# A change to a kernel

A Trainium2 kernel in Tile for eight cores. Each change is traced through the code before it is run; then its result is given, and at the end why.

## The inputs

From the reference program:

~~~python
kernel_name = 'mk_seq_postln_d1_jaxref_r8_af33ec'
_drawn_inputs = setup_float32
def setup_float32(seed: int=0):
    np.random.seed(seed)
    _w = jnp.asarray
    def _L0_attn_setup():
        import jax, jax.numpy as jnp
        import numpy as np
        B, S, D = (4, 512, 128)
        key = jax.random.key(0)
        ks = jax.random.split(key, 7)
        scale = 1.0 / np.sqrt(D)
        return {'x': jax.random.normal(ks[0], (B, S, D), dtype=jnp.float32), 'W_in': jax.random.normal(ks[1], (D, D), dtype=jnp.float32) * scale, 'W_select': jax.random.normal(ks[2], (D, D), dtype=jnp.float32) * scale, 'W_gate': jax.random.normal(ks[3], (D, D), dtype=jnp.float32) * scale, 'W_out': jax.random.normal(ks[4], (D, D), dtype=jnp.float32) * scale, 'W_delta': jax.random.normal(ks[5], (D, D), dtype=jnp.float32) * scale, 'log_a': jax.random.normal(ks[6], (D,), dtype=jnp.float32) * 0.1}
    _L0_attn_in = _L0_attn_setup()
    def _L0_ffn_setup():
        import jax, jax.numpy as jnp
        import numpy as np
        TOPK = 8
        BN_EPS = 1e-05
        key = jax.random.key(0)
        ks = jax.random.split(key, 5)
        b, n, d = (2, 128, 128)
        h, nk, kd = (8, 32, 128)
        ne = nk * nk
        scale = 0.02
        return {'inputs': jax.random.normal(ks[0], (b, n, d), jnp.float32), 'gamma': jnp.ones((d,), jnp.float32), 'beta': jnp.zeros((d,), jnp.float32), 'w_q': jax.random.normal(ks[1], (2 * h * kd, d), jnp.float32) * scale, 'keys': jax.random.normal(ks[2], (h, nk, 2, kd), jnp.float32) * scale, 'key_in': jax.random.normal(ks[3], (ne, d), jnp.float32) * scale, 'key_out': jax.random.normal(ks[4], (ne, d), jnp.float32) * scale}
    _L0_ffn_in = _L0_ffn_setup()
    _d = {'L0_attn_x': _L0_attn_in['x'], 'L0_attn_W_in': _L0_attn_in['W_in'], 'L0_attn_W_select': _L0_attn_in['W_select'], 'L0_attn_W_gate': _L0_attn_in['W_gate'], 'L0_attn_W_out': _L0_attn_in['W_out'], 'L0_attn_W_delta': _L0_attn_in['W_delta'], 'L0_attn_log_a': _L0_attn_in['log_a'], 'L0_ffn_gamma': _L0_ffn_in['gamma'], 'L0_ffn_beta': _L0_ffn_in['beta'], 'L0_ffn_w_q': _L0_ffn_in['w_q'], 'L0_ffn_keys': _L0_ffn_in['keys'], 'L0_ffn_key_in': _L0_ffn_in['key_in'], 'L0_ffn_key_out': _L0_ffn_in['key_out']}
    _x0 = _d['L0_attn_x']
    _d['L0_attn_x'] = jax.random.normal(jax.random.fold_in(jax.random.key(0), 1), (4, 1024, 128), dtype=_x0.dtype)
    del _x0
    return _d
def setup_float32(seed=0):
    import zlib
    import numpy as np
    out = dict(_drawn_inputs(seed))
    spreads = {'L0_ffn_gamma': (1.0, 0.6), 'L0_ffn_beta': (0.0, 0.8)}
    factors = {'L0_attn_log_a': 7.388,
     'L0_ffn_w_q': 8.0,
     'L0_ffn_keys': 8.0,
     'L0_ffn_key_in': 8.0,
     'L0_ffn_key_out': 8.0}
    for name, (base, spread) in spreads.items():
        noise = np.random.default_rng([zlib.crc32(name.encode()), seed]).standard_normal(out[name].shape)
        drawn = base * np.exp(spread * noise) if base else spread * noise
        out[name] = jnp.asarray(drawn.astype(out[name].dtype))
    for name, factor in factors.items():
        out[name] = (out[name] * factor).astype(out[name].dtype)
    return out
def setup_inputs():
    return {k: jnp.asarray(v).astype(jnp.bfloat16) for k, v in setup_float32(0).items()}
~~~

## The kernel

This version passes the check below.

~~~python
from concourse import mybir
import concourse.bass as bass
from concourse.masks import make_identity
ALU = mybir.AluOpType
AF = mybir.ActivationFunctionType
AX = mybir.AxisListType
f32 = mybir.dt.float32
bf = mybir.dt.bfloat16
GROUP = [list(range(8))]
SLACK = 2.0**-20
def input_shard_spec():
    return {"L0_attn_x": (("core_a", "core_b"), None, None)}
def kernel(tc, ins, outs):
    nc = tc.nc
    V, A, G_, PE, SP = nc.vector, nc.scalar, nc.gpsimd, nc.tensor, nc.sync
    def after(late, early):
        tc.add_manual_dep(
            late.ins,
            early.ins.name,
            mybir.DependencyInfo(mybir.DependencyClass.NoSync, mybir.DependencyReason.DATA),
            reason="activation table order",
        )
    with tc.sbuf_pool(name="c", bufs=1) as P, tc.sbuf_pool(name="w", bufs=4) as W2, tc.psum_pool(
        name="ps", bufs=4
    ) as PS:
        def T(shape, dt, name):
            return P.tile(shape, dt, name=name)
        def bank(shape, dt, name):
            return PS.tile(shape, dt, name=name, tag="b")
        def bank2(shape, dt, name):
            return PS.tile(shape, dt, name=name, tag="c", bufs=2)
        A.preload_act_table(AF.Softplus)
        x_sb = T([128, 8, 128], bf, "x_sb")
        w_sb = T([128, 5, 128], bf, "w_sb")
        xv = ins["L0_attn_x"][0].rearrange("(n p) d -> p n d", p=128)
        def ldw(q, i, n):
            q.dma_start(out=w_sb[:, i], in_=ins["L0_attn_" + n][:, :])
        SP.dma_start(out=x_sb[:, 0:4], in_=xv[:, 0:4])
        ldw(A, 0, "W_delta")
        SP.dma_start(out=x_sb[:, 4:8], in_=xv[:, 4:8])
        ldw(A, 1, "W_in")
        ldw(SP, 2, "W_select")
        ldw(SP, 3, "W_gate")
        ldw(SP, 4, "W_out")
        loga = T([128, 1], bf, "loga")
        gam = T([128, 1], bf, "gam")
        bet = T([128, 1], bf, "bet")
        SP.dma_start(out=loga[:], in_=ins["L0_attn_log_a"].rearrange("(p o) -> p o", o=1))
        keys_sb = T([128, 4, 128], bf, "keys_sb")
        SP.dma_start(
            out=keys_sb[:],
            in_=ins["L0_ffn_keys"].rearrange("h k p e -> (h k p) e").rearrange("(n r) e -> r n e", r=128),
        )
        wq_sb = T([128, 16, 128], bf, "wq_sb")
        SP.dma_start(out=wq_sb[:], in_=ins["L0_ffn_w_q"].rearrange("(n e) d -> e n d", e=128))
        kin_sb = T([128, 8, 128], bf, "kin_sb")
        SP.dma_start(out=kin_sb[:], in_=ins["L0_ffn_key_in"].rearrange("(n e) d -> e n d", e=128))
        SP.dma_start(out=gam[:], in_=ins["L0_ffn_gamma"].rearrange("(p o) -> p o", o=1))
        SP.dma_start(out=bet[:], in_=ins["L0_ffn_beta"].rearrange("(p o) -> p o", o=1))
        KO = T([128, 32, 128], bf, "KO")
        for q in range(4):
            SP.dma_start(
                out=KO[32 * q : 32 * q + 32], in_=ins["L0_ffn_key_out"].rearrange("(x y) d -> x y d", y=32)
            )
        idb = T([128, 128], bf, "idb")
        idf = T([128, 128], f32, "idf")
        make_identity(nc, idb[:])
        make_identity(nc, idf[:])
        mhalf = T([128, 4], f32, "mhalf")
        V.memset(mhalf[:], -0.5)
        half = V.partition_id() & 1
        xT = T([128, 1024], bf, "xT")
        wT = T([128, 5, 128], bf, "wT")
        for c in range(2):
            ps = bank([128, 512], bf, "ps_x")
            for i in range(4):
                PE.transpose(ps[:, i * 128 : i * 128 + 128], x_sb[:, c * 4 + i], idb[:])
            V.tensor_copy(xT[:, c * 512 : c * 512 + 512], ps[:])
            ps = bank([128, 3, 128], bf, "ps_w")
            if c == 0:
                for i in range(2):
                    PE.transpose(ps[:, i], w_sb[:, i], idb[:])
                V.tensor_copy(wT[:, 0:2], ps[:, 0:2])
            else:
                for i in range(3):
                    PE.transpose(ps[:, i], w_sb[:, 2 + i], idb[:])
                V.tensor_copy(wT[:, 2:4], ps[:, 0:2])
                V.tensor_scalar(wT[:, 4], ps[:, 2], 0.25, None, op0=ALU.mult)
        xoT = T([128, 512], bf, "xoT")
        na = T([128, 1], f32, "na")
        sp_ = T([128, 1024], f32, "sp_")
        dec = T([128, 1024], f32, "dec")
        ti = T([128, 1024], f32, "ti")
        ts_ = T([128, 1024], f32, "ts_")
        u2 = T([128, 1024], f32, "u2")
        st = T([128, 1024], f32, "st")
        tg = T([128, 512], f32, "tg")
        def proj(i, c):
            ps = bank2([128, 2, 512], f32, "ps_p") if i == 0 else bank([128, 512], f32, "ps_p1")
            o = ps[:, c] if i == 0 else ps[:]
            PE.matmul(o, wT[:, i], xT[:, c * 512 : c * 512 + 512], start=True, stop=True)
            return o
        C = [slice(0, 512), slice(512, 1024)]
        sps = []
        for c in range(2):
            sps.append(A.activation(sp_[:, C[c]], proj(0, c), AF.Softplus))
            V.tensor_scalar(sp_[:, C[c]], sp_[:, C[c]], 1e-4, None, op0=ALU.max)
        V.tensor_copy(xoT[:], xT[:, bass.ds(half * 512, 512)])
        k = A.activation(na[:], loga[:], AF.Tanh, scale=0.5)
        after(k, sps[1])
        V.tensor_scalar(na[:], na[:], 1.0, -0.5, op0=ALU.add, op1=ALU.mult)
        for c in range(2):
            k = A.activation(ti[:, C[c]], proj(1, c), AF.Tanh)
            after(k, sps[1])
            k = A.activation(ts_[:, C[c]], proj(2, c), AF.Tanh, scale=0.5)
            after(k, sps[1])
            if c == 1:
                psg = bank2([128, 512], f32, "psg")
                PE.matmul(psg[:], wT[:, 3], xoT[:], start=True, stop=True)
                A.activation(tg[:], psg[:], AF.Tanh, scale=0.5)
            V.scalar_tensor_tensor(u2[:, C[c]], ts_[:, C[c]], 1.0, ti[:, C[c]], op0=ALU.add, op1=ALU.mult)
            k = A.activation(dec[:, C[c]], sp_[:, C[c]], AF.Exp, scale=na[:])
            after(k, sps[1])
            V.tensor_tensor_scan(
                out=st[:, C[c]],
                data0=dec[:, C[c]],
                data1=u2[:, C[c]],
                initial=0.0 if c == 0 else st[:, 511:512],
                op0=ALU.mult,
                op1=ALU.add,
            )
        oT = T([128, 512], bf, "oT")
        V.scalar_tensor_tensor(
            oT[:], tg[:], 1.0, st[:, bass.ds(half * 512, 512)], op0=ALU.add, op1=ALU.mult
        )
        psy = bank2([128, 4, 128], f32, "psy")
        xln = T([128, 4, 128], f32, "xln")
        s1 = T([128, 4, 6], f32, "s1")
        a1 = T([128, 4, 2], f32, "a1")
        r1 = T([128, 4], f32, "r1")
        for i in range(4):
            tk = slice(i * 128, i * 128 + 128)
            PE.matmul(psy[:, i], oT[:, tk], wT[:, 4], start=True, stop=False)
            PE.matmul(psy[:, i], xoT[:, tk], idb[:], start=False, stop=True)
        for i in range(4):
            V.bn_stats(s1[:, i], psy[:, i])
            V.bn_aggr(a1[:, i], s1[:, i])
        V.tensor_scalar(r1[:], a1[:, :, 1], 1e-5, None, op0=ALU.add)
        G_.tensor_tensor(r1[:], r1[:], mhalf[:], op=ALU.pow)
        nm = T([128, 4], f32, "nm")
        V.scalar_tensor_tensor(nm[:], a1[:, :, 0], -1.0, r1[:], op0=ALU.mult, op1=ALU.mult)
        for i in range(4):
            if i % 2 == 0:
                V.tensor_scalar(
                    xln[:, i], psy[:, i], a1[:, i, 0:1], r1[:, i : i + 1], op0=ALU.subtract, op1=ALU.mult
                )
            else:
                A.activation(xln[:, i], psy[:, i], AF.Identity, bias=nm[:, i : i + 1], scale=r1[:, i : i + 1])
        psx = bank2([128, 512], f32, "psx")
        for i in range(4):
            PE.transpose(psx[:, i * 128 : i * 128 + 128], xln[:, i], idf[:])
        s2 = T([128, 6], f32, "s2")
        s2g = T([128, 8, 6], f32, "s2g")
        V.bn_stats(s2[:], psx[:])
        with tc.collective(replica_groups=GROUP, shared_outs=[s2g[:]], sems=1) as cc:
            inc = cc.remote_dma_broadcast_einops(
                s2g[:], s2[:], remote_sem=cc.sems[0], repeat="R p f -> S p R f"
            )
            cc.wait_inc(cc.sems[0], inc, acquire=[s2g[:]])
        xlnT = T([128, 512], f32, "xlnT")
        xlnTb = T([128, 512], bf, "xlnTb")
        A.copy(xlnTb[:], psx[:])
        V.tensor_copy(xlnT[:], psx[:])
        keysT = T([128, 512], bf, "keysT")
        ps = bank([128, 512], bf, "ps_k")
        for i in range(4):
            PE.transpose(ps[:, i * 128 : i * 128 + 128], keys_sb[:, i], idb[:])
        V.tensor_copy(keysT[:], ps[:])
        kv = keysT[:].rearrange("e (h k p) -> e p h k", h=8, p=2)
        psm = bank([128, 512], f32, "psm")
        for p in range(2):
            for h in range(8):
                j = p * 8 + h
                PE.matmul(psm[:, j * 32 : j * 32 + 32], wq_sb[:, j], kv[:, p, h], start=True, stop=True)
        MT = T([128, 512], f32, "MT")
        V.tensor_copy(MT[:], psm[:])
        kinT = T([128, 1024], bf, "kinT")
        ps = bank([128, 1024], bf, "ps_ki")
        for i in range(8):
            PE.transpose(ps[:, i * 128 : i * 128 + 128], kin_sb[:, i], idb[:])
        V.tensor_copy(kinT[:], ps[:])
        Gt = T([128, 4, 32, 32], bf, "Gt")
        kiv = kinT[:].rearrange("d (x y) -> d y x", y=32)
        xqv = xlnTb[:].rearrange("d (i q s) -> d q i s", q=4, s=32)
        gelus = []
        for c in range(4):
            pso = bank2([128, 8, 128], f32, "pso")
            for y in range(8):
                for q in range(4):
                    PE.matmul(
                        pso[32 * q : 32 * q + 32, y], kiv[:, 8 * c + y], xqv[:, q], start=True, stop=True,
                        tile_position=(0, 32 * q),
                    )
            gelus.append(
                A.activation(Gt[:].rearrange("p i s y -> p y (i s)")[:, 8 * c : 8 * c + 8], pso[:], AF.Gelu)
            )
        a2 = T([128, 2], f32, "a2")
        r2 = T([128, 1], f32, "r2")
        gs = T([128, 1], f32, "gs")
        ncc = T([128, 1], f32, "ncc")
        V.bn_aggr(a2[:], s2g[:].rearrange("p r f -> p (r f)"))
        V.tensor_scalar(r2[:], a2[:, 1:2], 1e-5, None, op0=ALU.add)
        G_.tensor_tensor(r2[:], r2[:], mhalf[:, 0:1], op=ALU.pow)
        V.tensor_tensor(gs[:], r2[:], gam[:], op=ALU.mult)
        V.scalar_tensor_tensor(ncc[:], a2[:, 0:1], gs[:], bet[:], op0=ALU.mult, op1=ALU.subtract)
        xnT = T([128, 512], f32, "xnT")
        Ss = []
        for i in range(4):
            tk = slice(i * 128, i * 128 + 128)
            V.tensor_scalar(xnT[:, tk], xlnT[:, tk], gs[:], ncc[:], op0=ALU.mult, op1=ALU.subtract)
            pss = bank([128, 512], f32, "pss")
            PE.matmul(pss[:], xnT[:, tk], MT[:], start=True, stop=True)
            S = W2.tile([128, 2, 8, 32], f32, name="S")
            A.copy(S[:].rearrange("p a h k -> p (a h k)"), pss[:])
            Ss.append((S, pss))
        eps = T([128, 1], f32, "eps")
        V.memset(eps[:], 1e-5)
        z_all = T([128, 4, 128], bf, "z_all")
        every = T([128, 4, 8, 128], bf, "every")
        outv = outs[0][:, :, :].flatten().rearrange("(r i p d) -> i p r d", r=8, i=4, p=128)
        def act(*a, **kw):
            k = A.activation(*a, **kw)
            after(k, gelus[3])
            return k
        X = [{} for _ in range(4)]
        def w(i, name, shape, dt=f32):
            t = W2.tile(shape, dt, name=name)
            X[i][name] = t
            return t
        def topk(i):
            S, pss = Ss[i]
            psv = pss[:].rearrange("p (a h k) -> p a h k", a=2, h=8)
            mx = w(i, "mx", [128, 2, 8, 8])
            for j in range(16):
                V.max(mx[:, j // 8, j % 8], psv[:, j // 8, j % 8])
            D = w(i, "D", [128, 2, 2, 8, 32])
            for r in range(2):
                G_.tensor_tensor(
                    D[:, :, r], S[:], mx[:, :, :, r : r + 1].to_broadcast([128, 2, 8, 32]), op=ALU.subtract
                )
            ex = w(i, "ex", [128, 8, 32], bf)
            act(ex[:], D[:, 0, 0], AF.Exp)
            cand = w(i, "cand", [128, 8, 20])
            mxx, mxy = mx[:, 0], mx[:, 1]
            V.tensor_tensor(cand[:, :, 0:8], mxx[:, :, 0:1].to_broadcast([128, 8, 8]), mxy[:], op=ALU.add)
            V.tensor_tensor(
                cand[:, :, 8:12], mxx[:, :, 1:2].to_broadcast([128, 8, 4]), mxy[:, :, 0:4], op=ALU.add
            )
            V.tensor_tensor(
                cand[:, :, 12:18], mxx[:, :, 2:8], mxy[:, :, 0:1].to_broadcast([128, 8, 6]), op=ALU.add
            )
            V.tensor_tensor(
                cand[:, :, 18:20], mxx[:, :, 2:4], mxy[:, :, 1:2].to_broadcast([128, 8, 2]), op=ALU.add
            )
            top = w(i, "top", [128, 8, 8])
            for h in range(8):
                V.max(top[:, h], cand[:, h])
            u = w(i, "u", [128, 2, 8, 2])
            tz = w(i, "tz", [128, 8, 8])
            ez = w(i, "ez", [128, 8, 8])
            zs = w(i, "zs", [128, 8])
            lz = w(i, "lz", [128, 8])
            V.tensor_tensor(tz[:], top[:], top[:, :, 0:1].to_broadcast([128, 8, 8]), op=ALU.subtract)
            act(ez[:], tz[:], AF.Exp)
            for a in range(2):
                V.tensor_tensor(
                    u[:, a], mx[:, a, :, 0:2], top[:, :, 7:8].to_broadcast([128, 8, 2]), op=ALU.subtract
                )
            sl = w(i, "sl", [128, 1])
            V.tensor_reduce(
                sl[:], mx[:].rearrange("p a h r -> p (a h r)"), axis=AX.X, op=ALU.max, apply_absolute_value=True
            )
            V.tensor_scalar(sl[:], sl[:], -SLACK, None, op0=ALU.mult)
            sc = w(i, "sc", [128, 2, 2, 8, 32])
            for a in range(2):
                for r in range(2):
                    G_.tensor_tensor(
                        sc[:, a, r], S[:, a], u[:, 1 - a, :, r : r + 1].to_broadcast([128, 8, 32]), op=ALU.add
                    )
            V.reduce_sum(zs[:], ez[:], axis=AX.X)
            act(lz[:], zs[:], AF.Ln)
            dz = w(i, "dz", [128, 8, 32])
            G_.tensor_tensor(dz[:], D[:, 1, 0], lz[:].unsqueeze(2).to_broadcast([128, 8, 32]), op=ALU.subtract)
            ey = w(i, "ey", [128, 8, 32], bf)
            act(ey[:], dz[:], AF.Exp)
        def factors(i):
            x = X[i]
            D, sc, sl, ex, ey = x["D"], x["sc"], x["sl"], x["ex"], x["ey"]
            Lt = w(i, "Lt", [128, 4, 8, 32], bf)
            Rt = w(i, "Rt", [128, 4, 8, 32], bf)
            LT = w(i, "LT", [128, 32, 32], bf)
            RT = w(i, "RT", [128, 32, 32], bf)
            exx = w(i, "exx", [128, 8, 32], bf)
            def rep(t):
                return t[:].rearrange("p h k -> p (h k)").unsqueeze(1).to_broadcast([128, 2, 256])
            def fl(t):
                return t.rearrange("p r h k -> p r (h k)")
            def flip(src, dst):
                V.transpose(
                    dst[:].rearrange("p s k -> p (s k)").bitcast(f32).rearrange("p (s a) -> p a s", a=16),
                    src[:].rearrange("p r h k -> p (r h k)").bitcast(f32).rearrange("p (c a) -> p a c", a=16),
                )
            V.scalar_tensor_tensor(exx[:], D[:, 0, 1], 0.0, ex[:], op0=ALU.is_lt, op1=ALU.mult)
            V.scalar_tensor_tensor(
                fl(Lt[:, 0:2]), fl(D[:, 0]), 0.0, rep(ex), op0=ALU.is_equal, op1=ALU.mult
            )
            V.scalar_tensor_tensor(fl(Lt[:, 2:4]), fl(sc[:, 0]), sl[:], rep(exx), op0=ALU.is_ge, op1=ALU.mult)
            flip(Lt, LT)
            V.scalar_tensor_tensor(
                fl(Rt[:, 2:4]), fl(D[:, 1]), 0.0, rep(ey), op0=ALU.is_equal, op1=ALU.mult
            )
            V.scalar_tensor_tensor(fl(Rt[:, 0:2]), fl(sc[:, 1]), sl[:], rep(ey), op0=ALU.is_ge, op1=ALU.mult)
            flip(Rt, RT)
            psc = bank2([128, 32, 32], f32, "psc")
            Cs = w(i, "Cs", [128, 32, 32], bf)
            for c in range(2):
                for s in range(16 * c, 16 * c + 16):
                    for q in range(4):
                        qs = slice(32 * q, 32 * q + 32)
                        PE.matmul(
                            psc[qs, s], LT[qs, s], RT[qs, s], start=True, stop=True, tile_position=(32 * q, 32 * q)
                        )
                cs = slice(16 * c, 16 * c + 16)
                A.copy(Cs[:, cs], psc[:, cs])
        def up(i):
            Cs = X[i]["Cs"]
            H = w(i, "H", [128, 32, 32], bf)
            V.tensor_tensor(H[:], Cs[:], Gt[:, i], op=ALU.mult)
            psu = bank([128, 128], f32, "psu")
            X[i]["psu"] = psu
            for y in range(32):
                for q in range(4):
                    qs = slice(32 * q, 32 * q + 32)
                    PE.matmul(
                        psu[qs], H[qs, :, y], KO[qs, y], start=(y == 0), stop=(y == 31),
                        tile_position=(32 * q, 32 * q),
                    )
        def ln2(i):
            psu = X[i]["psu"]
            z = w(i, "z", [128, 128])
            V.tensor_tensor(z[:], psu[:], xln[:, i], op=ALU.add)
            s3 = w(i, "s3", [128, 6])
            a3 = w(i, "a3", [128, 2])
            r3 = w(i, "r3", [128, 1])
            V.bn_stats(s3[:], z[:])
            V.bn_aggr(a3[:], s3[:])
            act(r3[:], a3[:, 1:2], AF.Ln, bias=eps[:])
            act(r3[:], r3[:], AF.Exp, scale=-0.5)
            V.tensor_scalar(z_all[:, i], z[:], a3[:, 0:1], r3[:], op0=ALU.subtract, op1=ALU.mult)
            with tc.collective(replica_groups=GROUP, shared_outs=[every[:, i]], sems=1) as cc:
                inc = cc.remote_dma_broadcast_einops(
                    every[:, i], z_all[:, i], remote_sem=cc.sems[0], repeat="R p f -> S p R f"
                )
                cc.wait_inc(cc.sems[0], inc, acquire=[every[:, i]])
            SP.dma_start(out=outv[i], in_=every[:, i])
        topk(0)
        topk(1)
        factors(0)
        topk(2)
        up(0)
        factors(1)
        ln2(0)
        topk(3)
        up(1)
        factors(2)
        ln2(1)
        up(2)
        factors(3)
        ln2(2)
        up(3)
        ln2(3)
~~~

## The check

Each version is built for the chip and then run in the instruction-level simulator with its race detector on. The run must end, and the outputs must be finite and agree with the reference within bounds. A version can fail by a data race, a semaphore race, a deadlock, NaN or inf, wrong values, a read of memory that it has not written, or a refusal by the build. The simulator fills memory that was never written with NaN and refuses most reads of bytes that still belong to an earlier tile. Tile gives a tile its slot at its first write; tiles of one tag take their slots in the order in which the code first writes them, while other ready work may be reordered; a deadlock over slots is found when the kernel is built.

## Change 1, to the kernel above

~~~diff
--- before.py
+++ after.py
@@ -35,17 +35,17 @@
         xv = ins["L0_attn_x"][0].rearrange("(n p) d -> p n d", p=128)
         def ldw(q, i, n):
             q.dma_start(out=w_sb[:, i], in_=ins["L0_attn_" + n][:, :])
+        ldw(SP, 0, "W_delta")
         SP.dma_start(out=x_sb[:, 0:4], in_=xv[:, 0:4])
-        ldw(A, 0, "W_delta")
         SP.dma_start(out=x_sb[:, 4:8], in_=xv[:, 4:8])
         ldw(A, 1, "W_in")
-        ldw(SP, 2, "W_select")
-        ldw(SP, 3, "W_gate")
-        ldw(SP, 4, "W_out")
+        ldw(A, 2, "W_select")
         loga = T([128, 1], bf, "loga")
         gam = T([128, 1], bf, "gam")
         bet = T([128, 1], bf, "bet")
         SP.dma_start(out=loga[:], in_=ins["L0_attn_log_a"].rearrange("(p o) -> p o", o=1))
+        ldw(SP, 3, "W_gate")
+        ldw(SP, 4, "W_out")
         keys_sb = T([128, 4, 128], bf, "keys_sb")
         SP.dma_start(
             out=keys_sb[:],
@@ -54,14 +54,13 @@
         wq_sb = T([128, 16, 128], bf, "wq_sb")
         SP.dma_start(out=wq_sb[:], in_=ins["L0_ffn_w_q"].rearrange("(n e) d -> e n d", e=128))
         kin_sb = T([128, 8, 128], bf, "kin_sb")
-        SP.dma_start(out=kin_sb[:], in_=ins["L0_ffn_key_in"].rearrange("(n e) d -> e n d", e=128))
+        KO = T([128, 8, 128], bf, "KO")
+        for t, n in ((kin_sb, "key_in"), (KO, "key_out")):
+            src = ins["L0_ffn_" + n].rearrange("(x g y) d -> g x y d", g=4, y=8)
+            for g in range(4):
+                SP.dma_start(out=t[32 * g : 32 * g + 32], in_=src[g])
         SP.dma_start(out=gam[:], in_=ins["L0_ffn_gamma"].rearrange("(p o) -> p o", o=1))
         SP.dma_start(out=bet[:], in_=ins["L0_ffn_beta"].rearrange("(p o) -> p o", o=1))
-        KO = T([128, 32, 128], bf, "KO")
-        for q in range(4):
-            SP.dma_start(
-                out=KO[32 * q : 32 * q + 32], in_=ins["L0_ffn_key_out"].rearrange("(x y) d -> x y d", y=32)
-            )
         idb = T([128, 128], bf, "idb")
         idf = T([128, 128], f32, "idf")
         make_identity(nc, idb[:])
@@ -71,21 +70,23 @@
         half = V.partition_id() & 1
         xT = T([128, 1024], bf, "xT")
         wT = T([128, 5, 128], bf, "wT")
-        for c in range(2):
+        def wtrans(i0, i1):
+            ps = bank([128, 2, 128], bf, "ps_w")
+            for i in range(i0, i1):
+                PE.transpose(ps[:, i - i0], w_sb[:, i], idb[:])
+            return ps
+        def xtrans(c):
             ps = bank([128, 512], bf, "ps_x")
             for i in range(4):
                 PE.transpose(ps[:, i * 128 : i * 128 + 128], x_sb[:, c * 4 + i], idb[:])
             V.tensor_copy(xT[:, c * 512 : c * 512 + 512], ps[:])
-            ps = bank([128, 3, 128], bf, "ps_w")
-            if c == 0:
-                for i in range(2):
-                    PE.transpose(ps[:, i], w_sb[:, i], idb[:])
-                V.tensor_copy(wT[:, 0:2], ps[:, 0:2])
-            else:
-                for i in range(3):
-                    PE.transpose(ps[:, i], w_sb[:, 2 + i], idb[:])
-                V.tensor_copy(wT[:, 2:4], ps[:, 0:2])
-                V.tensor_scalar(wT[:, 4], ps[:, 2], 0.25, None, op0=ALU.mult)
+        V.tensor_copy(wT[:, 0], wtrans(0, 1)[:, 0])
+        xtrans(0)
+        xtrans(1)
+        V.tensor_copy(wT[:, 1:3], wtrans(1, 3)[:])
+        ps = wtrans(3, 5)
+        V.tensor_copy(wT[:, 3], ps[:, 0])
+        V.tensor_scalar(wT[:, 4], ps[:, 1], 0.25, None, op0=ALU.mult)
         xoT = T([128, 512], bf, "xoT")
         na = T([128, 1], f32, "na")
         sp_ = T([128, 1024], f32, "sp_")
@@ -114,10 +115,6 @@
             after(k, sps[1])
             k = A.activation(ts_[:, C[c]], proj(2, c), AF.Tanh, scale=0.5)
             after(k, sps[1])
-            if c == 1:
-                psg = bank2([128, 512], f32, "psg")
-                PE.matmul(psg[:], wT[:, 3], xoT[:], start=True, stop=True)
-                A.activation(tg[:], psg[:], AF.Tanh, scale=0.5)
             V.scalar_tensor_tensor(u2[:, C[c]], ts_[:, C[c]], 1.0, ti[:, C[c]], op0=ALU.add, op1=ALU.mult)
             k = A.activation(dec[:, C[c]], sp_[:, C[c]], AF.Exp, scale=na[:])
             after(k, sps[1])
@@ -129,33 +126,43 @@
                 op0=ALU.mult,
                 op1=ALU.add,
             )
+        psg = bank2([128, 512], f32, "psg")
+        PE.matmul(psg[:], wT[:, 3], xoT[:], start=True, stop=True)
+        kg = A.activation(tg[:], psg[:], AF.Tanh, scale=0.5)
+        after(kg, k)
+        kl = A.preload_act_table(AF.Gelu)
+        after(kl, kg)
         oT = T([128, 512], bf, "oT")
         V.scalar_tensor_tensor(
             oT[:], tg[:], 1.0, st[:, bass.ds(half * 512, 512)], op0=ALU.add, op1=ALU.mult
         )
-        psy = bank2([128, 4, 128], f32, "psy")
         xln = T([128, 4, 128], f32, "xln")
         s1 = T([128, 4, 6], f32, "s1")
         a1 = T([128, 4, 2], f32, "a1")
         r1 = T([128, 4], f32, "r1")
-        for i in range(4):
-            tk = slice(i * 128, i * 128 + 128)
-            PE.matmul(psy[:, i], oT[:, tk], wT[:, 4], start=True, stop=False)
-            PE.matmul(psy[:, i], xoT[:, tk], idb[:], start=False, stop=True)
-        for i in range(4):
-            V.bn_stats(s1[:, i], psy[:, i])
+        psy = []
+        for j in range(2):
+            ps = bank2([128, 2, 128], f32, "psy")
+            for i in (2 * j, 2 * j + 1):
+                tk = slice(i * 128, i * 128 + 128)
+                PE.matmul(ps[:, i % 2], oT[:, tk], wT[:, 4], start=True, stop=False)
+                PE.matmul(ps[:, i % 2], xoT[:, tk], idb[:], start=False, stop=True)
+                psy.append(ps[:, i % 2])
+        for i in range(4):
+            V.bn_stats(s1[:, i], psy[i])
+        for i in range(4):
             V.bn_aggr(a1[:, i], s1[:, i])
         V.tensor_scalar(r1[:], a1[:, :, 1], 1e-5, None, op0=ALU.add)
         G_.tensor_tensor(r1[:], r1[:], mhalf[:], op=ALU.pow)
         nm = T([128, 4], f32, "nm")
         V.scalar_tensor_tensor(nm[:], a1[:, :, 0], -1.0, r1[:], op0=ALU.mult, op1=ALU.mult)
-        for i in range(4):
-            if i % 2 == 0:
+        for i in (0, 2, 1, 3):
+            if i < 2:
                 V.tensor_scalar(
-                    xln[:, i], psy[:, i], a1[:, i, 0:1], r1[:, i : i + 1], op0=ALU.subtract, op1=ALU.mult
+                    xln[:, i], psy[i], a1[:, i, 0:1], r1[:, i : i + 1], op0=ALU.subtract, op1=ALU.mult
                 )
             else:
-                A.activation(xln[:, i], psy[:, i], AF.Identity, bias=nm[:, i : i + 1], scale=r1[:, i : i + 1])
+                A.activation(xln[:, i], psy[i], AF.Identity, bias=nm[:, i : i + 1], scale=r1[:, i : i + 1])
         psx = bank2([128, 512], f32, "psx")
         for i in range(4):
             PE.transpose(psx[:, i * 128 : i * 128 + 128], xln[:, i], idf[:])
@@ -175,7 +182,7 @@
         ps = bank([128, 512], bf, "ps_k")
         for i in range(4):
             PE.transpose(ps[:, i * 128 : i * 128 + 128], keys_sb[:, i], idb[:])
-        V.tensor_copy(keysT[:], ps[:])
+        after(A.copy(keysT[:], ps[:]), kg)
         kv = keysT[:].rearrange("e (h k p) -> e p h k", h=8, p=2)
         psm = bank([128, 512], f32, "psm")
         for p in range(2):
@@ -183,27 +190,24 @@
                 j = p * 8 + h
                 PE.matmul(psm[:, j * 32 : j * 32 + 32], wq_sb[:, j], kv[:, p, h], start=True, stop=True)
         MT = T([128, 512], f32, "MT")
-        V.tensor_copy(MT[:], psm[:])
-        kinT = T([128, 1024], bf, "kinT")
-        ps = bank([128, 1024], bf, "ps_ki")
-        for i in range(8):
-            PE.transpose(ps[:, i * 128 : i * 128 + 128], kin_sb[:, i], idb[:])
-        V.tensor_copy(kinT[:], ps[:])
-        Gt = T([128, 4, 32, 32], bf, "Gt")
-        kiv = kinT[:].rearrange("d (x y) -> d y x", y=32)
-        xqv = xlnTb[:].rearrange("d (i q s) -> d q i s", q=4, s=32)
+        after(A.copy(MT[:], psm[:]), kg)
+        kinT = T([128, 8, 128], bf, "kinT")
+        ps = bank([128, 8, 128], bf, "ps_ki")
+        for y in range(8):
+            PE.transpose(ps[:, y], kin_sb[:, y], idb[:])
+        after(A.copy(kinT[:], ps[:]), kg)
+        Gt = T([128, 8, 512], bf, "Gt")
         gelus = []
         for c in range(4):
-            pso = bank2([128, 8, 128], f32, "pso")
-            for y in range(8):
-                for q in range(4):
-                    PE.matmul(
-                        pso[32 * q : 32 * q + 32, y], kiv[:, 8 * c + y], xqv[:, q], start=True, stop=True,
-                        tile_position=(0, 32 * q),
-                    )
-            gelus.append(
-                A.activation(Gt[:].rearrange("p i s y -> p y (i s)")[:, 8 * c : 8 * c + 8], pso[:], AF.Gelu)
-            )
+            pso = bank2([128, 2, 512], f32, "pso")
+            for y in range(2):
+                PE.matmul(pso[:, y], kinT[:, 2 * c + y], xlnTb[:], start=True, stop=True)
+            k = A.activation(Gt[:, 2 * c : 2 * c + 2], pso[:], AF.Gelu)
+            after(k, kl)
+            gelus.append(k)
+        ke = A.preload_act_table(AF.Exp)
+        for k in gelus:
+            after(ke, k)
         a2 = T([128, 2], f32, "a2")
         r2 = T([128, 1], f32, "r2")
         gs = T([128, 1], f32, "gs")
@@ -230,7 +234,7 @@
         outv = outs[0][:, :, :].flatten().rearrange("(r i p d) -> i p r d", r=8, i=4, p=128)
         def act(*a, **kw):
             k = A.activation(*a, **kw)
-            after(k, gelus[3])
+            after(k, ke)
             return k
         X = [{} for _ in range(4)]
         def w(i, name, shape, dt=f32):
@@ -239,17 +243,16 @@
             return t
         def topk(i):
             S, pss = Ss[i]
-            psv = pss[:].rearrange("p (a h k) -> p a h k", a=2, h=8)
             mx = w(i, "mx", [128, 2, 8, 8])
             for j in range(16):
-                V.max(mx[:, j // 8, j % 8], psv[:, j // 8, j % 8])
+                V.max(mx[:, j // 8, j % 8], S[:, j // 8, j % 8])
             D = w(i, "D", [128, 2, 2, 8, 32])
             for r in range(2):
                 G_.tensor_tensor(
                     D[:, :, r], S[:], mx[:, :, :, r : r + 1].to_broadcast([128, 2, 8, 32]), op=ALU.subtract
                 )
-            ex = w(i, "ex", [128, 8, 32], bf)
-            act(ex[:], D[:, 0, 0], AF.Exp)
+            e = w(i, "e", [128, 2, 8, 32], bf)
+            act(e[:], D[:, :, 0], AF.Exp)
             cand = w(i, "cand", [128, 8, 20])
             mxx, mxy = mx[:, 0], mx[:, 1]
             V.tensor_tensor(cand[:, :, 0:8], mxx[:, :, 0:1].to_broadcast([128, 8, 8]), mxy[:], op=ALU.add)
@@ -265,44 +268,51 @@
             top = w(i, "top", [128, 8, 8])
             for h in range(8):
                 V.max(top[:, h], cand[:, h])
-            u = w(i, "u", [128, 2, 8, 2])
+            u = w(i, "u", [128, 2, 2, 8])
             tz = w(i, "tz", [128, 8, 8])
             ez = w(i, "ez", [128, 8, 8])
-            zs = w(i, "zs", [128, 8])
-            lz = w(i, "lz", [128, 8])
+            rz = w(i, "rz", [128, 8])
+            for a in range(2):
+                V.tensor_tensor(
+                    u[:, a],
+                    top[:, :, 7].unsqueeze(1).to_broadcast([128, 2, 8]),
+                    mx[:, a, :, 0:2].rearrange("p h r -> p r h"),
+                    op=ALU.subtract,
+                )
+            sc = w(i, "sc", [128, 2, 2, 8, 32])
+            for a in range(2):
+                G_.tensor_tensor(
+                    sc[:, a],
+                    u[:, 1 - a].unsqueeze(3).to_broadcast([128, 2, 8, 32]),
+                    S[:, a].unsqueeze(1).to_broadcast([128, 2, 8, 32]),
+                    op=ALU.subtract,
+                )
             V.tensor_tensor(tz[:], top[:], top[:, :, 0:1].to_broadcast([128, 8, 8]), op=ALU.subtract)
             act(ez[:], tz[:], AF.Exp)
-            for a in range(2):
-                V.tensor_tensor(
-                    u[:, a], mx[:, a, :, 0:2], top[:, :, 7:8].to_broadcast([128, 8, 2]), op=ALU.subtract
-                )
             sl = w(i, "sl", [128, 1])
             V.tensor_reduce(
                 sl[:], mx[:].rearrange("p a h r -> p (a h r)"), axis=AX.X, op=ALU.max, apply_absolute_value=True
             )
-            V.tensor_scalar(sl[:], sl[:], -SLACK, None, op0=ALU.mult)
-            sc = w(i, "sc", [128, 2, 2, 8, 32])
-            for a in range(2):
-                for r in range(2):
-                    G_.tensor_tensor(
-                        sc[:, a, r], S[:, a], u[:, 1 - a, :, r : r + 1].to_broadcast([128, 8, 32]), op=ALU.add
-                    )
-            V.reduce_sum(zs[:], ez[:], axis=AX.X)
-            act(lz[:], zs[:], AF.Ln)
-            dz = w(i, "dz", [128, 8, 32])
-            G_.tensor_tensor(dz[:], D[:, 1, 0], lz[:].unsqueeze(2).to_broadcast([128, 8, 32]), op=ALU.subtract)
-            ey = w(i, "ey", [128, 8, 32], bf)
-            act(ey[:], dz[:], AF.Exp)
+            V.tensor_scalar(sl[:], sl[:], SLACK, None, op0=ALU.mult)
+            V.reduce_sum(rz[:], ez[:], axis=AX.X)
+            V.reciprocal(rz[:], rz[:])
+            en = w(i, "en", [128, 2, 8, 32], bf)
+            G_.tensor_tensor(
+                en[:],
+                e[:],
+                rz[:].unsqueeze(1).unsqueeze(3).to_broadcast([128, 2, 8, 32]),
+                op=ALU.mult,
+            )
         def factors(i):
             x = X[i]
-            D, sc, sl, ex, ey = x["D"], x["sc"], x["sl"], x["ex"], x["ey"]
+            D, sc, sl, e, en = x["D"], x["sc"], x["sl"], x["e"], x["en"]
             Lt = w(i, "Lt", [128, 4, 8, 32], bf)
             Rt = w(i, "Rt", [128, 4, 8, 32], bf)
             LT = w(i, "LT", [128, 32, 32], bf)
             RT = w(i, "RT", [128, 32, 32], bf)
             exx = w(i, "exx", [128, 8, 32], bf)
             def rep(t):
-                return t[:].rearrange("p h k -> p (h k)").unsqueeze(1).to_broadcast([128, 2, 256])
+                return t.rearrange("p h k -> p (h k)").unsqueeze(1).to_broadcast([128, 2, 256])
             def fl(t):
                 return t.rearrange("p r h k -> p r (h k)")
             def flip(src, dst):
@@ -310,53 +320,49 @@
                     dst[:].rearrange("p s k -> p (s k)").bitcast(f32).rearrange("p (s a) -> p a s", a=16),
                     src[:].rearrange("p r h k -> p (r h k)").bitcast(f32).rearrange("p (c a) -> p a c", a=16),
                 )
-            V.scalar_tensor_tensor(exx[:], D[:, 0, 1], 0.0, ex[:], op0=ALU.is_lt, op1=ALU.mult)
-            V.scalar_tensor_tensor(
-                fl(Lt[:, 0:2]), fl(D[:, 0]), 0.0, rep(ex), op0=ALU.is_equal, op1=ALU.mult
-            )
-            V.scalar_tensor_tensor(fl(Lt[:, 2:4]), fl(sc[:, 0]), sl[:], rep(exx), op0=ALU.is_ge, op1=ALU.mult)
+            act(Lt[:, 0], D[:, 0, 0], AF.Exp, scale=1e30)
+            act(Rt[:, 2], D[:, 1, 0], AF.Exp, scale=1e30)
+            V.scalar_tensor_tensor(Lt[:, 1], D[:, 0, 1], 0.0, e[:, 0], op0=ALU.is_equal, op1=ALU.mult)
+            V.scalar_tensor_tensor(Rt[:, 3], D[:, 1, 1], 0.0, e[:, 1], op0=ALU.is_equal, op1=ALU.mult)
+            V.scalar_tensor_tensor(exx[:], D[:, 0, 1], 0.0, en[:, 0], op0=ALU.is_lt, op1=ALU.mult)
+            V.scalar_tensor_tensor(fl(Lt[:, 2:4]), fl(sc[:, 0]), sl[:], rep(exx[:]), op0=ALU.is_le, op1=ALU.mult)
             flip(Lt, LT)
             V.scalar_tensor_tensor(
-                fl(Rt[:, 2:4]), fl(D[:, 1]), 0.0, rep(ey), op0=ALU.is_equal, op1=ALU.mult
-            )
-            V.scalar_tensor_tensor(fl(Rt[:, 0:2]), fl(sc[:, 1]), sl[:], rep(ey), op0=ALU.is_ge, op1=ALU.mult)
+                fl(Rt[:, 0:2]), fl(sc[:, 1]), sl[:], rep(en[:, 1]), op0=ALU.is_le, op1=ALU.mult
+            )
             flip(Rt, RT)
-            psc = bank2([128, 32, 32], f32, "psc")
-            Cs = w(i, "Cs", [128, 32, 32], bf)
+            psc = bank2([128, 128, 8], f32, "psc")
+            Cs = w(i, "Cs", [128, 8, 128], bf)
             for c in range(2):
-                for s in range(16 * c, 16 * c + 16):
-                    for q in range(4):
+                for s in range(32):
+                    for q in (2 * c, 2 * c + 1):
                         qs = slice(32 * q, 32 * q + 32)
-                        PE.matmul(
-                            psc[qs, s], LT[qs, s], RT[qs, s], start=True, stop=True, tile_position=(32 * q, 32 * q)
-                        )
-                cs = slice(16 * c, 16 * c + 16)
-                A.copy(Cs[:, cs], psc[:, cs])
+                        for g in range(4):
+                            PE.matmul(
+                                psc[32 * g : 32 * g + 32, 32 * q + s], LT[qs, s], RT[qs, s, 8 * g : 8 * g + 8],
+                                start=True, stop=True, tile_position=(32 * q, 32 * g),
+                            )
+                ts = slice(64 * c, 64 * c + 64)
+                A.copy(Cs[:, :, ts], psc[:, ts].rearrange("p t y -> p y t"))
         def up(i):
             Cs = X[i]["Cs"]
-            H = w(i, "H", [128, 32, 32], bf)
-            V.tensor_tensor(H[:], Cs[:], Gt[:, i], op=ALU.mult)
+            H = w(i, "H", [128, 8, 128], bf)
+            V.tensor_tensor(H[:], Cs[:], Gt[:, :, i * 128 : i * 128 + 128], op=ALU.mult)
             psu = bank([128, 128], f32, "psu")
             X[i]["psu"] = psu
-            for y in range(32):
-                for q in range(4):
-                    qs = slice(32 * q, 32 * q + 32)
-                    PE.matmul(
-                        psu[qs], H[qs, :, y], KO[qs, y], start=(y == 0), stop=(y == 31),
-                        tile_position=(32 * q, 32 * q),
-                    )
+            PE.matmul(psu[:], xlnT[:, i * 128 : i * 128 + 128], idf[:], start=True, stop=False)
+            for y in range(8):
+                PE.matmul(psu[:], H[:, y], KO[:, y], start=False, stop=(y == 7))
         def ln2(i):
             psu = X[i]["psu"]
-            z = w(i, "z", [128, 128])
-            V.tensor_tensor(z[:], psu[:], xln[:, i], op=ALU.add)
             s3 = w(i, "s3", [128, 6])
             a3 = w(i, "a3", [128, 2])
             r3 = w(i, "r3", [128, 1])
-            V.bn_stats(s3[:], z[:])
+            V.bn_stats(s3[:], psu[:])
             V.bn_aggr(a3[:], s3[:])
-            act(r3[:], a3[:, 1:2], AF.Ln, bias=eps[:])
-            act(r3[:], r3[:], AF.Exp, scale=-0.5)
-            V.tensor_scalar(z_all[:, i], z[:], a3[:, 0:1], r3[:], op0=ALU.subtract, op1=ALU.mult)
+            V.tensor_scalar(r3[:], a3[:, 1:2], 1e-5, None, op0=ALU.add)
+            G_.tensor_tensor(r3[:], r3[:], mhalf[:, 0:1], op=ALU.pow)
+            V.tensor_scalar(z_all[:, i], psu[:], a3[:, 0:1], r3[:], op0=ALU.subtract, op1=ALU.mult)
             with tc.collective(replica_groups=GROUP, shared_outs=[every[:, i]], sems=1) as cc:
                 inc = cc.remote_dma_broadcast_einops(
                     every[:, i], z_all[:, i], remote_sem=cc.sems[0], repeat="R p f -> S p R f"
~~~

### Trace

1. The hunks in order.
 - Loads: `W_delta` moves to SP, `W_select` to the A queue. `KO` becomes [128, 8, 128]. `kin_sb` and `KO` are filled by four 32-partition DMAs each.
 - Weight and x transposes: `wtrans`/`xtrans`, tag "b".
 - `psg` moves after the scan loop; `kg`, `kl` are added.
 - `psy` becomes two "c" tiles; `xln` is split i<2 on V, else A.
 - `keysT`, `MT`, `kinT` copies move to A; `Gt` is [128, 8, 512]; `pso` is [128, 2, 512]; `ke` is added.
 - `topk`: maxima come from `S`; `e`, `en`, `rz` replace `ex`, `ey`, `lz`, `dz`; signs of `u`, `sc`, `sl` flip.
 - `factors`: one-hots by Exp with `scale=1e30`; `psc` is [128, 128, 8] with 16 tile positions.
 - `up`: residual matmul plus eight full matmuls. `ln2` reads `psu` directly and uses `pow`.

2. Are all key rows loaded? `"(x g y) d -> g x y d", g=4, y=8` gives expert x*32+8g+y. For g=0 partitions 0..31 are written, for g=2 64..95, for g=3 96..127; each has 8x128 elements. Both tiles are fully written before use.

3. Weights: `wtrans(0, 1)` writes column 0 and only `[:, 0]` is read. `wtrans(1, 3)` fills both columns for `wT[:, 1:3]`; `wtrans(3, 5)` supplies 3 and 4, the latter with 0.25. Every wT index 0..4 is written. No unwritten half is read.

4. Slots of "c" (2 slots of 4 KiB, two banks each): `ps_p`, `ps_p`, `psg`, `psy`, `psy`, `psx`, four `pso`, four `psc`. `psy` 0 needs `ps_p` 0 or 1 freed by Softplus, which does not depend on later "c" tiles. `psx` needs all `xln`, whose writers are the last readers of both `psy`. `pso` 0 can take the other `psy` slot. No cycle appears. Tag "b" has four 2 KiB slots; `ps_ki` is 8*128*2 = 2048 bytes. The four `pss` are freed by `A.copy(S...)` since `topk` now reads `S`. Together the tags use 4+4 banks, all eight.

5. Could the A ordering edges close a cycle? Order is last `dec`, `kg`, `kl`, gelus, `ke`, then every `act`. The copies of `keysT`, `MT`, `kinT` follow `kg` and feed the gelus or `pss`. Nothing before `kg` depends on a gelu. The chain is acyclic.

6. `psy`: for i=0 the group is start then accumulate, closed before i=1 opens in the same bank. A later `start=True` clears bits, not data, so i=0's sum survives. V reads tile 0 and A tile 1 in the final pass, in different banks.

7. Gelu layout: `kinT[:, 2*c+y]` has columns 32g+x, so `pso[:, y]` is [expert, 512 tokens], 2 KiB, one bank. For c=0, y is 0 and 1; c=3 ends at y=7. `Gt[:, y, token]` matches `KO[:, y]` on partition 32g+x.

8. Threshold algebra: old test is S + (mx - top7) >= -SLACK*m. New `sc` is (top7 - mx) - S <= SLACK*m, the negation on both sides; `sl` is now positive. `u[:, 1-a]` is [128, 2, 8] with r first, and `sc[:, a]` is [128, 2, 8, 32]. Shapes agree.

9. Does normalisation occur once per pair? Ranks 0,1: `Lt[:, 0]` is 1 or `Lt[:, 1]` is `e`, times `en` in Rt. Ranks 2,3: `exx` from `en`, times 1 or `e`. One factor of `rz` each. `ez` sums at least 1, so the reciprocal is finite.

10. Could `scale=1e30` overflow? D is zero at the maximum, giving exp(0)=1. Otherwise D is negative; a difference of tens gives about -1e31, finite, and exp gives 0. On the chip even -inf maps to 0 by the special result. No NaN arises.

11. `psc` writes. The loop is c, s, q in (2c, 2c+1), g, with `tile_position=(32 * q, 32 * g)`. The output is `psc[32g:32g+32, 32q+s]`, 8 fp32. A token takes 32 bytes, so tokens 0..63 (c=0) fill bank 0, 64..127 bank 1.
 First trips, c=0, s=0: q=0 issues row tile 0 to quadrants 0,1,2,3 of bank 0; q=1 issues row tile 32 to quadrants 0,1,2,3 of the same bank 0, at token 32. Middle, s=16: tokens 16 and 48, again bank 0. Last, c=1, s=31: q=2 writes token 95 and q=3 token 127, both bank 1, same four quadrants.

12. Does anything order those pairs? The removed code used `(32 * q, 32 * q)`: row tile q wrote quadrant q alone, so no two row tiles shared a bank × quadrant. Now adjacent row tiles do. On the Trainium skill's PSUM page, PSUM Partial Sum Buffer, two TensorE writes from different row tiles of one tiling mode into one bank × quadrant raise a collision, with error at four or more fp32 columns; here there are eight. TensorE, "Matmul & The Clock Gate", says matmuls on different row groups run concurrently, starts about 4 ns apart. Only queue order stands between the q=0 and q=1 instructions, and the two belong to one `psc` tile, so no separate bank is given. This stays open.

13. The copies are sound by comparison: `A.copy(Cs[:, :, ts], psc[:, ts]...)` reads bank 0 for c=0 after its matmuls, while c=1 writes bank 1. Values too would be right: output partition 32g+x, y in 0..7.

14. `up`: `xlnT` slice times `idf` gives xln for the 128 tokens with `start=True`, then eight accumulating matmuls, the last with `stop` at y=7. All use the full array. `ln2` on V reads `psu`; the G op reads only SBUF `r3` and `mhalf`. `every` handling is unchanged.

15. Weighing: layouts, algebra, slots and table order hold. The one place no line closes is step 11: two row tiles in one bank and quadrant, recurring on every s of every `factors`. Whether the detector models concurrent row tiles is not shown; if it does, the first `factors(0)` meets the conflict. The forecast is a PSUM bank conflict, with a pass as the alternative.

Verdict before the run: it fails with a data race (chance of passing: 46 in 100).

### Result

The version failed with a data race.

~~~text
concourse.bass_interp.WorkerRaceCondition: Worker process crashed during simulation: 1 (exit code 1), 2 (exit code 1), 3 (exit code 1), 4 (exit code 1), 5 (exit code 1), 6 (exit code 1), 7 (exit code 1), 8 (exit code 1)
Worker 1 raised bass_rust.PsumBankConflict: PSUM bank conflict (core 0): PE WRITE(psc_475) and the earlier PE WRITE(psc_475) both use PSUM bank 4, partitions 0-31, and nothing orders them: the earlier instruction is PE instruction #142 and engine PE is only synchronized with PE instructions through #136. PSUM collision: two Tensor Engine matmuls from different row tiles (stationary operands at SBUF partitions 0 and 32, tiling mode 32x32) write the same PSUM bank quadrant (partitions 0-31 and 0-31) without ordering. The PE array runs different row tiles of one tiling mode concurrently; on trn2  [cut]
Prior Instruction I-477 :  PE Matmult wait:S[DVE_88]>=116 out=[dt.float32@psc_475_set:[[1024, 32], [1, 8]]] in=[dt.bfloat16@RT_464_set:[[1024, 32], [1, 8]], dt.bfloat16@LT_463_set:[[1024, 32], [1, 32]]] start_tensor_calc=True stop_tensor_calc=True tile_size=(32, 32) tile_position=(0, 0) ldweights=False  layer=timed_kernel
Current Instruction I-481 :  PE Matmult out=[dt.float32@psc_475_set+256:[[1024, 32], [1, 8]]] in=[dt.bfloat16@RT_464_set+32768:[[1024, 32], [1, 8]], dt.bfloat16@LT_463_set+32768:[[1024, 32], [1, 32]]] start_tensor_calc=True stop_tensor_calc=True tile_size=(32, 32) tile_position=(32, 0) ldweights=False  layer=timed_kernel
Prior Instruction Traceback:
File "kernel.py", line 374, in kernel
factors(0)
File "kernel.py", line 341, in factors
PE.matmul(
~~~

## Trying a fix

Steps 11 and 12 found this: I-477 and I-481 are the q=0 and q=1 matmuls (s=0, g=0), both in `psc_475` at bank 4, partitions 0-31. A repair can give each row tile a separate bank; `psc` is the only printed place.

~~~diff
--- before.py
+++ after.py
@@ -332,7 +332,7 @@
             )
             flip(Rt, RT)
-            psc = bank2([128, 128, 8], f32, "psc")
             Cs = w(i, "Cs", [128, 8, 128], bf)
             for c in range(2):
+                psc = bank2([128, 64, 16], f32, "psc")
                 for s in range(32):
                     for q in (2 * c, 2 * c + 1):
@@ -340,9 +340,9 @@
                         for g in range(4):
                             PE.matmul(
-                                psc[32 * g : 32 * g + 32, 32 * q + s], LT[qs, s], RT[qs, s, 8 * g : 8 * g + 8],
+                                psc[32 * g : 32 * g + 32, 32 * (q % 2) + s, 0:8], LT[qs, s], RT[qs, s, 8 * g : 8 * g + 8],
                                 start=True, stop=True, tile_position=(32 * q, 32 * g),
                             )
                 ts = slice(64 * c, 64 * c + 64)
-                A.copy(Cs[:, :, ts], psc[:, ts].rearrange("p t y -> p y t"))
+                A.copy(Cs[:, :, ts], psc[:, :, 0:8].rearrange("p t y -> p y t"))
         def up(i):
             Cs = X[i]["Cs"]
~~~

Each token now takes 64 bytes, so 32 tokens fill exactly one 2 KiB bank: even q writes bank 0, odd q bank 1. The pair c=1 has its own tile, and a slot is reused only after `A.copy` has waited for its matmuls. The tile stays 4 KiB; tag "c" gains four psc tiles, freed by copies in order. Columns 8 to 15 are never read. The risk left is a later fault that the first one hid. Chance of passing: 86 in 100.

The patched version passed the check.

The run confirms that one bank per row tile removes the conflict and that outputs agree; the patched version was not run on a chip. The patch cures the fault: q=0 and q=1 stay unordered, in separate banks. It leaves half of each bank unused. One `factors` call takes both "c" slots, so the next call's first matmuls wait for this call's c=0 copy. A separate bank per row tile is not the only repair: an ordering between the two row tiles' matmuls, or a layout that puts them in different quadrants as the removed `tile_position` did, would also keep the rule.

## Why change 1 failed

The rule is on the Trainium skill's PSUM page: TensorE matmuls from different row tiles of one tiling mode may not write one bank and quadrant without ordering, and queue order does not supply it. At four or more fp32 columns the skill measured error 1004, and these matmuls write eight, so a chip is harmed too. Before the change, `(32 * q, 32 * q)` kept row tile q in quadrant q alone.

The trace in hindsight. Steps 11 and 12 decided it, and they hold: tokens 0 and 32 share a bank and its quadrants, and the removed tile position was rightly named as the protection. The result settles the doubt in step 15, since the detector does model concurrent row tiles. The low certainty came from that doubt, although the cited rule already forbade the pair. The pass of the patched version bears out the values that steps 8 to 10 and 13 expected; the failing run had stopped in the first `factors(0)`.

To carry over. When a change to `tile_position` or the PSUM layout decouples the output quadrant from the row tile, compute bank and quadrant for each pair of row tiles that can run together, since queue order on TensorE does not order them.
